# Two attention layers, each with a top-two mixture of experts

A Trainium2 kernel in raw Bass, and a series of changes to it. Each change is traced through the code, then its result is given.

The kernel runs two transformer layers over 8192 tokens, held as 64 tiles of 128 in `XN`, with residuals in `RS`. In each layer `route` computes a slot for each of a token's two experts, `scatter` sends rows of `XN` to DRAM by indirect DMA from the Pool queue, and `experts` runs slices of 256 rows through triple-buffered weights and rows. Layer 1 attention builds operands in `prep1`, row maxima in `maxima` and writes results back to `XN` in `post1`, interleaved as generators over 32 batches. Ordering is written by hand: `Queue.sig` counts one per instruction, `Lane` counts 16 per DMA, and later instructions wait on the returned (semaphore, count) tokens. `barrier()` makes every queue in `engines` wait for the last count of all queues and lanes.

## The inputs

The reference program's inputs, by name, type and shape:

~~~text
L0_attn_x: float32 [32, 256, 128]
L0_attn_Wq1: float32 [128, 128]
L0_attn_Wk1: float32 [128, 128]
L0_attn_Wq2: float32 [128, 128]
L0_attn_Wk2: float32 [128, 128]
L0_attn_Wv: float32 [128, 128]
L0_attn_Wout: float32 [128, 128]
L0_ffn_gate_w: float32 [128, 8]
L0_ffn_bias: float32 [8]
L0_ffn_up_w: float32 [8, 128, 512]
L0_ffn_up_b: float32 [8, 512]
L0_ffn_down_w: float32 [8, 512, 128]
L0_ffn_down_b: float32 [8, 128]
L0_ffn_sw_up: float32 [128, 512]
L0_ffn_sb_up: float32 [512]
L0_ffn_sw_down: float32 [512, 128]
L0_ffn_sb_down: float32 [128]
L1_attn_q_w: float32 [128, 128]
L1_attn_k_w: float32 [128, 128]
L1_attn_v_w: float32 [128, 128]
L1_attn_o_w: float32 [128, 128]
L1_attn_o_b: float32 [128]
L1_attn_unity_scale: float32 []
L1_ffn_wg: float32 [128, 8]
L1_ffn_w1: float32 [8, 128, 512]
L1_ffn_b1: float32 [8, 512]
L1_ffn_w2: float32 [8, 512, 128]
L1_ffn_b2: float32 [8, 128]
~~~

## The kernel

This version passes the check below. Parts that the changes do not touch are left out, as marked.

~~~python
from contextlib import ExitStack
import concourse.bass as bass
from concourse import mybir
F32 = mybir.dt.float32
BF16 = mybir.dt.bfloat16
I32 = mybir.dt.int32
ALU = mybir.AluOpType
ACT = mybir.ActivationFunctionType
AX = mybir.AxisListType
P = 128
T = 8192
NT = T // P
NB = 32
E = 8
C = 128
HID = 512
SL = 256
NX0 = 2 * T // SL + E - 1
NX1 = 2 * T // SL
CAP = 2048
QSLOT = [0, 0, 1, 1, 0, 2]
KSLOT = [0, 1, 0, 1, 2, 0]
NEG = -1.0e30
class Queue:
    def __init__(self, engine, sem):
        self.engine, self.sem, self.n, self.waited = engine, sem, 0, {}
    def wait(self, *tokens):
        for t in tokens:
            if t is None:
                continue
            sem, count = t
            if self.waited.get(sem.name, 0) < count:
                self.waited[sem.name] = count
                self.engine.wait_ge(sem, count)
    def do(self, f, *tokens):
        self.wait(*tokens)
        f(self.engine)
    def sig(self, f, *tokens):
        self.wait(*tokens)
        self.n += 1
        f(self.engine).then_inc(self.sem, 1)
        return self.sem, self.n
    def dma(self, lane, f, *tokens):
        self.wait(*tokens)
        lane.n += 16
        f(self.engine).then_inc(lane.sem, 16)
        return lane.sem, lane.n
    def last(self):
        return (self.sem, self.n) if self.n else None
class Lane:
    def __init__(self, sem):
        self.sem, self.n = sem, 0
    def last(self):
        return (self.sem, self.n) if self.n else None
def view(ap, off, dims):
    return bass.AP(tensor=ap.tensor, offset=ap.offset + off, ap=[list(ap.ap[0])] + [list(d) for d in dims])
def bcast(ap, axis, n):
    v = ap.unsqueeze(axis)
    shape = list(v.shape)
    shape[axis] = n
    return v.to_broadcast(shape)
def program(nc, a, out):
    with ExitStack() as ctx:
        build(nc, a, out, ctx)
def build(nc, a, out, ctx):
    def sbx(stack, name, shape, dt=F32):
        return stack.enter_context(nc.sbuf_tensor("s_" + name, shape, dt))
    def sb(name, shape, dt=F32):
        return sbx(ctx, name, shape, dt)
    def sem(name):
        return ctx.enter_context(nc.semaphore(name))
# ... lines 72 to 74 left out
    lanes = []
    def lane(name):
        x = Lane(sem("l_" + name))
        lanes.append(x)
        return x
    def barrier():
        ends = [q.last() for q in engines] + [x.last() for x in lanes]
        for q in engines:
            q.wait(*[t for t in ends if t is not None and t[0] is not q.sem], q.last())
    PS = [ctx.enter_context(nc.psum_tensor(f"ps{k}", [P, 512], F32)) for k in range(8)]
    xd0 = nc.dram_tensor("xd0", (NX0 * SL, C), F32, kind="Internal").ap()
    yd0 = nc.dram_tensor("yd0", (NX0 * SL, C), F32, kind="Internal").ap()
    xd1 = nc.dram_tensor("xd1", (NX1 * SL + 2 * T, C), F32, kind="Internal").ap()
    yd1 = nc.dram_tensor("yd1", (NX1 * SL, C), F32, kind="Internal").ap()
    XN = sb("XN", [P, NT, C])
    XT = sb("XT", [P, T])
    RS = sb("RS", [P, NT, C])
# ... lines 92 to 97 left out
    LG = sb("LG", [P, NT, E])
# ... lines 99 to 121 left out
    def layer_norm(i0, n, src, ready, w6):
        for k in range(n):
            t = dve.sig(lambda e, k=k: e.bn_stats(w6[:, k, :], src[:, k, :]), ready)
            t2 = dve.sig(lambda e, k=k: e.bn_aggr(mv[:, i0 + k, :], w6[:, k, :]), t)
        return t2
    def rsq(i0, n, t2, tmp):
        t3 = dve.sig(lambda e: e.tensor_scalar(tmp[:, 0:n], mv[:, i0:i0 + n, 1], 1e-5, None, ALU.add), t2)
        return pool.sig(lambda e: e.tensor_tensor(rstd[:, i0:i0 + n], tmp[:, 0:n],
                                                  pw[:, 0:1].to_broadcast([P, n]), ALU.pow), t3, teps)
    def normalise(i0, n, src, t4, *more):
        for k in range(n):
            t = dve.sig(lambda e, k=k: e.tensor_scalar(XN[:, i0 + k, :], src[:, k, :], mv[:, i0 + k, 0:1],
                                                       rstd[:, i0 + k:i0 + k + 1], ALU.subtract, ALU.mult),
                        t4, *more)
        return t
# ... lines 137 to 171 left out
    def route(st, sc, tsc, layer):
        nm = f"r{layer}"
        O = sbx(st, nm + "O", [P, 2, NT, E])
# ... lines 175 to 182 left out
        SA = sbx(st, nm + "SA", [P, 2 * NT, E])
        SB = sbx(st, nm + "SB", [P, 2 * NT, E])
        TS = sbx(st, nm + "TS", [P, 2 * NT, E])
# ... lines 186 to 229 left out
        if layer == 0:
            b64 = big[:, :, 0:64]
            t = dve.sig(lambda e: e.tensor_tensor(b64, bcast(iota256, 1, E), bcast(cnt, 2, 64), ALU.is_lt), tpos)
            t = dve.sig(lambda e: e.tensor_reduce(base[:, 0, :], b64, AX.X, ALU.add), t)
            t = dve.sig(lambda e: e.tensor_copy(base[:, 1, :], base[:, 0, :]), t)
# ... lines 235 to 239 left out
        else:
            bs = eoff
        t = dve.sig(lambda e: e.tensor_tensor(ex[:], O2, bcast(bs, 1, 2 * NT), ALU.mult), t, tpos)
        t = dve.sig(lambda e: e.tensor_reduce(sf[:], ex[:], AX.X, ALU.add), t)
        fl = slots[:].rearrange("p k i -> p (k i)")
        if layer == 0:
            t = dve.sig(lambda e: e.tensor_tensor(sf[:], sf[:], pos[:], ALU.add), t)
            tsl = dve.sig(lambda e: e.tensor_copy(fl, sf[:]), t)
            tgs = dve.sig(lambda e: e.tensor_copy(gslot[:].rearrange("p k i -> p (k i)"), sf[:]), t)
            return O, base, big, tsl, tgs, tw, to, t
        v = c1[:].rearrange("p i e -> p (i e)")[:, 0:2 * NT]
        g = s2[:].rearrange("p i e -> p (i e)")[:, 0:2 * NT]
# ... lines 252 to 262 left out
        t = dve.sig(lambda e: e.tensor_tensor(h, h, g, ALU.add), t)
        tsl = dve.sig(lambda e: e.tensor_copy(fl, h), t)
        return O, base, big, tsl, tgs, tw, to, t
    barrier()
    ph.close()
    ph = ExitStack()
    SC = sbx(ph, "SC", [P, NT, E])
    DB = sbx(ph, "DB", [P, 16, C])
    Wd = sbx(ph, "Wd", [P, NT, E])
    WT = sbx(ph, "WT", [P, 4, P])
    idxw = sbx(ph, "idxw", [P, 72], I32)
    UB = sbx(ph, "UB", [P, 72, 4])
    upb = sbx(ph, "upb", [P, E, 4])
    rt = ExitStack()
    lw = lane("w")
    tdbz = pool.sig(lambda e: e.memset(DB[:], 0.0))
    for q in range(16):
        tdb = act.dma(lw, lambda e, q=q: e.dma_start(DB[8 * q:8 * q + 8, q, :], a["down_b"]), tdbz)
    tupb = act.dma(lw, lambda e: e.dma_start(upb[:], a["up_b"].rearrange("e (p j) -> p e j", j=4)))
    tdb = tupb
    t = dve.sig(lambda e: e.tensor_tensor(SC[:], PS[2][:].rearrange("p (i e) -> p i e", e=E), bcast(bias8[:], 1, NT), ALU.add), tlg, tconst)
    t = act.sig(lambda e: e.activation(SC[:], SC[:], ACT.Exp, scale=-1.0), t)
    t = dve.sig(lambda e: e.tensor_scalar(SC[:], SC[:], 1.0, None, ALU.add), t)
    t = dve.sig(lambda e: e.reciprocal(SC[:], SC[:]), t)
    O, base, big, tsl, tgs, tw, to, tfin = route(rt, SC, t, 0)
    lsc = lane("scatter")
    def scatter(xd, order, ln, *tokens):
        for i in order:
            for k in range(2):
                t = pool.dma(ln, lambda e, i=i, k=k: e.indirect_dma_start(
                    out=xd, out_offset=bass.IndirectOffsetOnAxis(ap=slots[:, k, i:i + 1], axis=0),
                    in_=XN[:, i, :], in_offset=None), *tokens)
        return t
    tscat = scatter(xd0, range(NT), lsc, tsl, tzero)
    t = dve.sig(lambda e: e.tensor_tensor(big[:], bcast(tix, 1, E), bcast(base[:, 1, :], 2, 72), ALU.is_ge), tfin)
    eid = SC[:].rearrange("p i e -> p (i e)")[:, 0:72]
    oh = SC[:].rearrange("p i e -> p (i e)")[:, 72:144]
    ixf = SC[:].rearrange("p i e -> p (i e)")[:, 144:216]
    t = dve.sig(lambda e: e.tensor_reduce(eid, big[:].rearrange("p e i -> p i e"), AX.X, ALU.add), t)
    te = dve.sig(lambda e: e.tensor_scalar(eid, eid, float(E - 1), None, ALU.min), t)
    t = dve.sig(lambda e: e.tensor_scalar(ixf, eid, float(P), pcol, ALU.mult, ALU.add), te)
    tidx = dve.sig(lambda e: e.tensor_copy(idxw[:], ixf), t)
    t = te
    tub = dve.sig(lambda e: e.memset(UB[:], 0.0))
    ub2 = big[:].rearrange("p e i -> p (e i)")[:, 0:288].rearrange("p (i j) -> p i j", j=4)
    for q in range(E):
        t = dve.sig(lambda e, q=q: e.tensor_scalar(oh, eid, float(q), None, ALU.is_equal), te, tub)
        t = dve.sig(lambda e, q=q: e.tensor_tensor(ub2, bcast(oh, 2, 4), bcast(upb[:, q, :], 1, 72), ALU.mult), t, tupb)
        tub = dve.sig(lambda e: e.tensor_tensor(UB[:], UB[:], ub2, ALU.add), t)
    tO = dve.sig(lambda e: e.tensor_tensor(O[:], O[:], bcast(wgt[:], 3, E), ALU.mult), tw, tfin)
    tWd = dve.sig(lambda e: e.tensor_tensor(Wd[:], O[:, 0, :, :], O[:, 1, :, :], ALU.add), tO)
    for q in range(4):
# ... lines 315 to 320 left out
    H = [sbx(fs, f"H{k}", [P, 4, 512]) for k in range(2)]
    swu = sbx(fs, "swu", [P, HID])
    swd = sbx(fs, "swd", [P, 4, C])
    sbu = sbx(fs, "sbu", [P, 4])
    sbd = sbx(fs, "sbd", [P, C])
    lf = lane("f")
    sp.dma(lf, lambda e: e.dma_start(swu[:], a["sw_up"]), *barrier_lite)
    sp.dma(lf, lambda e: e.dma_start(swd[:], a["sw_down"].rearrange("(p j) n -> p j n", j=4)))
    sp.dma(lf, lambda e: e.dma_start(sbu[:], a["sb_up"].rearrange("(p j) -> p j", j=4)))
    tsw = sp.dma(lf, lambda e: e.dma_start(sbd[:], a["sb_down"].partition_broadcast(P)))
    act.wait(*barrier_lite)
    up_free = [None] * 4
    dn_free = [None] * 2
    h_ready = {}
    h_free = [None, None]
    def shared_up(g):
        for j in range(4):
            t = pe.sig(lambda e, j=j: e.matmul(PS[j][:], view(swu[:], j, [[4, P]]), XT[:, g * 512:(g + 1) * 512],
                                               start=True, stop=True), tsw, up_free[j], tWT)
            up_free[j] = act.sig(lambda e, j=j: e.activation(H[g % 2][:, j, :], PS[j][:], ACT.Gelu, bias=sbu[:, j:j + 1]),
                                 t, h_free[g % 2], tsw)
        h_ready[g] = up_free[3]
    def shared_down(g):
        pb = PS[4 + g % 2]
        for c in range(4):
            i = 4 * g + c
            o = pb[:, c * P:(c + 1) * P]
            pe.do(lambda e, o=o, i=i: e.matmul(o, WT[:, i // 16, :], DB[:, i % 16, :], start=True, stop=False),
                  h_ready[g], dn_free[g % 2], tdb)
            for j in range(4):
                f = lambda e, o=o, j=j, c=c: e.matmul(o, H[g % 2][:, j, c * P:(c + 1) * P], swd[:, j, :],
                                                      start=False, stop=(j == 3))
                t = pe.sig(f)
        h_free[g % 2] = t
        dn_free[g % 2] = dve.sig(lambda e: e.tensor_tensor(
            RS[:, 4 * g:4 * g + 4, :], pb[:].rearrange("p (c n) -> p c n", c=4), bcast(sbd[:], 1, 4), ALU.add), t)
    shared_up(0)
    for g in range(1, 16):
# ... lines 359 to 361 left out
    def experts(st, n, xd, yd, wload, bias, func, obias, rows_ready, first):
        NWB = 3
        W = [sbx(st, f"W{n}_{k}", [P, 2, 512]) for k in range(NWB)]
        X = [sbx(st, f"X{n}_{k}", [P, 2, C]) for k in range(3)]
        XG = [sbx(st, f"XG{n}_{k}", [P, SL]) for k in range(2)]
        HH = [sbx(st, f"HH{n}_{k}", [P, 4, SL]) for k in range(2)]
        Y = [sbx(st, f"Y{n}_{k}", [P, 2, C]) for k in range(2)]
        lW = [lane(f"W{n}_{k}") for k in range(NWB)]
        lX = [lane(f"X{n}_{k}") for k in range(3)]
        lY = [lane(f"Y{n}_{k}") for k in range(2)]
        xr = xd[0:n * SL, :].rearrange("(i t p) c -> i p t c", p=P, t=2)
        yr = yd.rearrange("(i t p) c -> i p t c", p=P, t=2)
        wt, wuse, xt_, xuse, tpf, xg, xguse, hr, huse, yo = {}, {}, {}, {}, {}, {}, {}, {}, {}, {}
        wkey = {}
        def load(i):
            key = wload.key(i)
            if key not in wt:
                b = len(wt) % NWB
                wt[key] = (b, wload.load(i, W[b], lW[b], first, wuse.get(b)))
            wkey[i] = wt[key]
            xt_[i] = sp.dma(lX[i % 3], lambda e: e.dma_start(X[i % 3][:], xr[i]), rows_ready, first, xuse.get(i % 3))
        def turn(i):
            pb = PS[6 + i % 2]
            for t_ in range(2):
                t = pe.sig(lambda e, t_=t_: e.transpose(pb[:, t_ * P:(t_ + 1) * P], X[i % 3][:, t_, :], ident[:]),
                           xt_[i], tpf.get(i % 2))
            xuse[i % 3] = t
            xg[i] = tpf[i % 2] = dve.sig(lambda e: e.tensor_copy(XG[i % 2][:], pb[:, 0:SL]), t, xguse.get(i % 2))
        def up(i):
            b, tw_ = wkey[i]
            for j in range(4):
                w = wload.up(W[b], j)
                t = pe.sig(lambda e, j=j, w=w: e.matmul(PS[j][:, 0:SL], w, XG[i % 2][:], start=True, stop=True),
                           tw_, xg[i], up_free[j])
                f = lambda e, j=j: e.activation(HH[i % 2][:, j, :], PS[j][:, 0:SL], func, bias=bias(i, j))
                up_free[j] = act.sig(f, t, huse.get(i % 2), wload.bias_ready)
            xguse[i % 2] = t
            hr[i] = up_free[3]
# ... lines 400 to 428 left out
    class Gathered:
        bias_ready = tub
        n = [0]
        def key(self, i):
            return i
        def load(self, i, W, ln, *tokens):
            for h, src in ((0, a["up_w"].rearrange("e c i -> (e c) i")),
                           (1, a["down_w"].rearrange("e (p j) n -> (e p) (j n)", j=4))):
                t = pool.dma(ln, lambda e, h=h, src=src: e.indirect_dma_start(
                    out=W[:, h, :], out_offset=None, in_=src,
                    in_offset=bass.IndirectOffsetOnAxis(ap=idxw[:, i:i + 1], axis=0)), tidx, *tokens)
            return t
        def up(self, W, j):
            return view(W[:, 0, :], j, [[4, P]])
# ... lines 443 to 454 left out
    VM = [sbx(at, f"VM{k}", [P, 2 * 1024 + 64]) for k in range(2)]
    PQ = [sbx(at, f"PQ{k}", [P, 2, 3, 512], BF16) for k in range(2)]
    RT = [sbx(at, "RT", [P, 512])] * 2
    RQ = [sbx(at, f"RQ{k}", [P, 256]) for k in range(2)]
    RR = [sbx(at, f"RR{k}", [P, 256]) for k in range(2)]
    S1 = [sbx(at, f"S1{k}", [P, 384]) for k in range(3)]
    PP = [sbx(at, f"PP{k}", [P, 384]) for k in range(3)]
    YT = [sbx(at, "YT", [P, 256])] * 2
    XB = [sbx(at, "XB", [P, 2, C])] * 2
    YG = [sbx(at, "YG", [P, 2, 2, C])] * 2
    U = [sbx(at, "U", [P, 2, C])] * 2
    EX = [sbx(at, "EX", [P, 2, C])] * 2
    SX = [sbx(at, "SX", [P, 2, C])] * 2
# ... lines 468 to 590 left out
    def step(g):
        for x in g:
            next(x, None)
    def drain(gs):
        for x in gs:
            for _ in x:
                pass
    drain([prep0(0)])
    side = []
    for b in range(NB):
# ... lines 601 to 603 left out
        def pv(h):
            G, hh = h // 8, h % 8
            o = PS[4][64 * G:64 * G + 64, :]
            v = lambda c: VM[s][:, c * 1024 + G * 512 + hh * 64:c * 1024 + G * 512 + hh * 64 + 64]
            pe.sig(lambda e: e.matmul(o[:, 0:256], v(0), PP[h % 3][:, 0:256], start=(hh == 0), stop=False,
                                      skip_group_check=True), tp_[h], vm_ready[b], yt_free[0])
            t = pe.sig(lambda e: e.matmul(o[:, 128:256], v(1), PP[h % 3][:, 256:384], start=False, stop=(hh == 7),
                                          skip_group_check=True))
            use["PP", h % 3] = t
            return t
        for h in range(16):
            g, ah = h // 2, h % 2
            for m in range(2):
                pb = PS[2 * m + h % 2]
                K, Q = K6[s][ah], Q6[s]
# ... lines 619 to 627 left out
            sel = w[:].rearrange("p (b q) -> p b q", b=3)[:, 0:3:2, :]
            tm = pool.sig(lambda e, sel=sel: e.affine_select(out=sel, in_=sel, pattern=[[0, 2], [1, 128]], compare_op=ALU.is_ge,
                                                             fill=0.0, base=0, channel_multiplier=-1), ta)
            tp_[h] = dve.sig(lambda e, w=w, h=h: e.tensor_tensor(PP[h % 3][:], PS[2 + h % 2][:, 0:384], w[:], ALU.mult),
# ... lines 632 to 648 left out
    SC = sbx(rt, "SC1", [P, NT, E])
    mx = sbx(rt, "mx", [P, NT])
    tsm1 = act.dma(lc, lambda e: e.dma_start(small1[:], a["c_tok"]))
    t = dve.sig(lambda e: e.tensor_reduce(mx[:], LG[:], AX.X, ALU.max))
    t = dve.sig(lambda e: e.tensor_tensor(SC[:], LG[:], bcast(mx[:], 2, E), ALU.subtract), t)
    t = act.sig(lambda e: e.activation(SC[:], SC[:], ACT.Exp), t)
    t = dve.sig(lambda e: e.tensor_reduce(mx[:], SC[:], AX.X, ALU.add), t)
    t = dve.sig(lambda e: e.reciprocal(mx[:], mx[:]), t)
    t = dve.sig(lambda e: e.tensor_tensor(SC[:], SC[:], bcast(mx[:], 2, E), ALU.mult), t)
    t5 = act.sig(lambda e: e.activation(scl[:, 1:2], scl[:, 0:1], ACT.Exp, scale=-1.0))
    t5 = dve.sig(lambda e: e.tensor_scalar(scl[:, 1:2], scl[:, 1:2], 1.0, None, ALU.add), t5)
    t5 = dve.sig(lambda e: e.reciprocal(scl[:, 1:2], scl[:, 1:2]), t5)
    tscl = dve.sig(lambda e: e.tensor_scalar(scl[:, 0:1], scl[:, 1:2], 8.0 ** -0.5, None, ALU.mult), t5)
    _, _, _, tsl, tgs, tw, to, tfin = route(rt, SC, t, 1)
    ends = [pe.last(), act.last(), dve.last(), tsm1]
    barrier()
    rt.close()
    tscat_of = [scatter(xd1, range(8 * q, 8 * q + 8), lane(f"scatter{q}"), tsl, tzero) for q in range(8)]
    at = ExitStack()
    W1 = sbx(at, "W1", [P, 3, P])
    OW = sbx(at, "OW", [64, 2, P])
    OB = sbx(at, "OB", [P, C])
    BC = sbx(at, "BC", [P, 64])
    MQ = sbx(at, "MQ", [P, 2, P], BF16)
    AUG = sbx(at, "AUG", [P, 16, P], BF16)
    MVt = [sbx(at, f"MV{k}", [P, 256], BF16) for k in range(2)]
    XC = [sbx(at, "XC", [P, 4, P])] * 2
    Q6 = [sbx(at, f"Q7{k}", [P, 8, 256], BF16) for k in range(2)]
    K6 = [[sbx(at, f"K7{k}{h}", [P, 8, 512], BF16) for h in range(2)] for k in range(2)]
    VW = 4 * 2 * 576 + 64
    VM = [sbx(at, f"VN{k}", [P, VW]) for k in range(2)]
    PQ = [sbx(at, "PR", [P, 3, 768], BF16)] * 2
    R1 = sbx(at, "R1", [P, 768])
    MM = [sbx(at, f"MM{k}", [P, 2, 16]) for k in range(2)]
    MR = [sbx(at, f"MR{k}", [P, 2, 16]) for k in range(2)]
    MS = [[sbx(at, f"MS{k}{h}", [P, P], BF16) for h in range(2)] for k in range(2)]
    PP = [sbx(at, f"PX{k}", [P, 512]) for k in range(3)]
    BRD = sbx(at, "BRD", [P, 512])
    RD, BS, YS = BRD, BRD[0:64, :], BRD[0:64, :]
    la = lane("b")
    for d, s_ in ((W1[:], a["w1a"].rearrange("c (m n) -> c m n", m=3)), (OW[:], a["o_w"].rearrange("(g p) n -> p g n", g=2)),
                  (OB[:], a["o_b"].partition_broadcast(P)), (BC[:], a["c_bc"]), (MQ[:], a["c_mq"].rearrange("p (h n) -> p h n", h=2)),
                  (AUG[:], a["c_aug"].rearrange("p (h n) -> p h n", h=16)),
                  (MVt[0][0:64, :], a["c_mv"]), (MVt[1][0:64, :], a["c_mv"])):
        tcb = sp.dma(la, lambda e, d=d, s_=s_: e.dma_start(d, s_))
    tz = []
    for k in range(2):
        for x in (Q6[k], K6[k][0], K6[k][1], VM[k], MS[k][0], MS[k][1]) + (XC[0],) * (1 - k):
            t = dve.sig(lambda e, x=x: e.memset(x[:], 0.0))
    for k in range(2):
        for q in range(8):
            t1 = dve.sig(lambda e, k=k, q=q: e.memset(view(VM[k][:], q * 576 + 64, [[73, 8], [1, 1]]), 1.0), t)
    tz = t1
    lst = [lane(f"su{k}") for k in range(2)]
    st_ready, vm_ready, attn_done, s1done, mv_ready = {}, {}, {}, {}, {}
    use = {}
    def prep1(b):
        s = b % 2
        x0 = b * 256
        src = XT[:]
        X = XC[s][:].rearrange("p q n -> p (q n)")
        pool.sig(lambda e: e.tensor_copy(view(X, 0, [[128, 4], [1, 64]]), view(src, x0, [[0, 4], [4, 64]])), tz, use.get("XC"))
        for q in range(4):
            lo, n = max(64 * q - 8, 0), 20 - 2 * (q in (0, 3))
            o = 128 * q + 64 + (6 if q == 0 else 0)
            t = pool.sig(lambda e, o=o, lo=lo, n=n: e.tensor_copy(view(X, o, [[3, n], [1, 3]]), view(src, x0 + lo + 1, [[4, n], [1, 3]])))
        txc = t
        yield
        tk = pe.sig(lambda e: e.matmul(PS[5][:], W1[:, 1, :], X, start=True, stop=True), txc, tcb, use.get("P5"))
        tq = pe.sig(lambda e: e.matmul(PS[7][:, 0:256], W1[:, 0, :], XT[:, x0:x0 + 256], start=True, stop=True), use.get("P7"))
        yield
        ends = []
        th = []
        for o, n, pb, t in ((256, 512, PS[5], tk), (0, 256, PS[7], tq)):
            th.append(act.sig(lambda e, o=o, n=n, pb=pb: e.copy(PQ[s][:, 0, o:o + n], pb[:, 0:n]), t, use.get("PQ")))
        t1 = []
        for x, (o, n, pb, t) in enumerate(((256, 512, PS[5], tk), (0, 256, PS[7], tq))):
            t1.append(dve.sig(lambda e, o=o, n=n, pb=pb: e.tensor_tensor(R1[:, o:o + n], pb[:, 0:n], PQ[s][:, 0, o:o + n], ALU.subtract),
                              th[x], use.get("R1")))
        use["P5"], use["P7"] = t1
        yield
        tv = None
        for q in range(4):
            tv = pe.sig(lambda e, q=q: e.matmul(PS[5][:, q * P:(q + 1) * P], XC[s][:, q, :], W1[:, 2, :], start=True, stop=True), use["P5"])
        use["XC"] = tv
        for q in range(4):
            dst = view(VM[s][:], q * 1152, [[576, 2], [80, 8], [1, 8]])
            sr = PS[5][:, q * P:(q + 1) * P].rearrange("p (g h d) -> p g h d", g=2, h=8)
            t = act.sig(lambda e, dst=dst, sr=sr: e.copy(dst, sr), tv, attn_done.get(b - 2), tz)
        vm_ready[b] = use["P5"] = t
        yield
        tm = act.sig(lambda e: e.copy(PQ[s][:, 1, :], R1[:]), *t1)
        tl = dve.sig(lambda e: e.tensor_tensor(PQ[s][:, 2, :], R1[:], PQ[s][:, 1, :], ALU.subtract), tm)
        use["R1"] = tl
        free = [attn_done.get(b - 2), tz]
        for kind, slotmap in ((0, QSLOT), (1, KSLOT)):
            o, n = ((0, 256), (256, 512))[kind]
            for h in range(2):
                for p_ in range(6):
                    dst = (Q6[s] if kind == 0 else K6[s][h])[64 * h + 8 * p_:64 * h + 8 * p_ + 8, :, :]
                    sr = PQ[s][64 * h:64 * h + 64, slotmap[p_]:slotmap[p_] + 1, o:o + n]
                    t = sp.dma(lst[s], lambda e, d=dst, s_=sr: e.dma_start(d, s_), tl, *free)
        st_ready[b] = use["PQ"] = t
        yield
    def maxima(b):
        s = b % 2
        n_ = 0
        for hf in range(2):
            for hq in range(4):
                pb = PS[n_ % 2]
                pe.sig(lambda e, pb=pb, hf=hf: e.matmul(pb[:], identb[:], bcast(MQ[:, hf, :], 1, 4), start=True, stop=False,
                                                        skip_group_check=True), st_ready[b], tcb, use.get(("PS", n_ % 2)))
                for x in range(4):
                    h = 4 * hq + x
                    for q2 in range(2):
                        qb = 2 * hf + q2
                        t = pe.sig(lambda e, pb=pb, h=h, x=x, q2=q2, qb=qb: e.matmul(
                            pb[64 * q2:64 * q2 + 64, x * P:(x + 1) * P], Q6[s][:, h // 2, qb * 64:qb * 64 + 64],
                            K6[s][h % 2][:, h // 2, qb * P:(qb + 1) * P], start=False, stop=(x == 3), skip_group_check=True))
                tm = use["PS", n_ % 2] = dve.sig(lambda e, pb=pb, hf=hf, hq=hq: e.tensor_reduce(
                    MM[s][:, hf, 4 * hq:4 * hq + 4], pb[:].rearrange("p (x n) -> p x n", x=4), AX.X, ALU.max), t, use.get(("MM", s)))
                n_ += 1
                yield
        t = dve.sig(lambda e: e.tensor_scalar(MM[s][:], MM[s][:], -1.0, None, ALU.mult), tm)
        for part in range(3):
            for hf in range(2):
                o = MS[s][hf][:, 64 + 16 * part:80 + 16 * part]
                cur = MM[s] if part % 2 == 0 else MR[s]
                nxt = MR[s] if part % 2 == 0 else MM[s]
                th = dve.sig(lambda e, o=o, cur=cur, hf=hf: e.tensor_copy(o, cur[:, hf, :]), t, use.get(("MS", s)))
                if part < 2:
                    tn_ = dve.sig(lambda e, o=o, cur=cur, nxt=nxt, hf=hf: e.tensor_tensor(nxt[:, hf, :], cur[:, hf, :], o, ALU.subtract), th)
            if part < 2:
                t = tn_
        use["MM", s] = th
        yield
        for hf in range(2):
            t = pe.sig(lambda e, hf=hf: e.transpose(PS[6][:, hf * 64:hf * 64 + 64].bitcast(BF16), MS[s][hf][:], identb[:]), th, use.get("P6"))
        use["MS", s] = t
        mv_ready[b] = use["P6"] = act.sig(lambda e: e.copy(MVt[s][64:128, :], PS[6][64:128, 0:128].bitcast(BF16)), t, attn_done.get(b - 2))
        yield
    def post1(b, tpv):
        t = dve.sig(lambda e: e.reciprocal(RD[64:72, :], PS[4][64:72, :]), tpv, use.get("RD"))
        tb_ = pe.sig(lambda e: e.matmul(PS[6][0:64, :], BC[64:72, :], RD[64:72, :], start=True, stop=True), t, use.get("P6"), tcb)
        use["RD"] = tb_
        tc_ = use["P6"] = act.sig(lambda e: e.copy(BS, PS[6][0:64, :]), tb_, use.get("YS"))
        ty = dve.sig(lambda e: e.tensor_tensor(YS, PS[4][0:64, :], BS, ALU.mult), tc_, use.get("YS"))
        use["BS"] = use["P4"] = ty
        yield
        for c in range(2):
            for G in range(2):
                t = pe.sig(lambda e, c=c, G=G: e.matmul(PS[7][:, c * P:(c + 1) * P], YS[:, G * 256 + c * P:G * 256 + (c + 1) * P],
                                                        OW[:, G, :], start=(G == 0), stop=(G == 1)), ty, use.get("P7"))
        use["YS"] = t
        use["P7"] = dve.sig(lambda e: e.tensor_tensor(XN[:, 2 * b:2 * b + 2, :], PS[7][:, 0:256].rearrange("p (c n) -> p c n", c=2),
                                                      bcast(OB[:], 1, 2), ALU.add), t, tscat_of[b // 4], tcb)
        yield
    drain([prep1(0)])
    drain([maxima(0), prep1(1)])
    side = []
    for b in range(NB):
        s = b % 2
        gens = side + ([maxima(b + 1)] if b + 1 < NB else [])
        late = [prep1(b + 2)] if b + 2 < NB else []
        te_ = {}
        def pv(g):
            for x in range(2):
                h = 2 * g + x
                G, hh = h // 8, h % 8
                for qb in range(4):
                    v = VM[s][:, qb * 1152 + G * 576 + hh * 72:qb * 1152 + G * 576 + hh * 72 + 72]
                    t = pe.sig(lambda e, x=x, G=G, hh=hh, qb=qb, v=v: e.matmul(
                        PS[4][0:72, G * 256 + qb * 64:G * 256 + qb * 64 + 64], v, PP[g % 3][:, x * 256 + qb * 64:x * 256 + qb * 64 + 64],
                        start=(hh == 0 and qb == 0), stop=(hh == 7), skip_group_check=True), te_[g], vm_ready[b], use.get("P4"))
            use["PP", g % 3] = t
            return t
        for g in range(8):
            pb = PS[2 + g % 2]
            for x in range(2):
                h = 2 * g + x
                o = pb[:, x * 256:(x + 1) * 256]
                pe.sig(lambda e, o=o, h=h: e.matmul(o, AUG[:, h, :], MVt[s][:], start=True, stop=False, skip_group_check=True),
                       mv_ready[b], tcb, use.get(("PS", 2 + g % 2)))
                for qb in range(4):
                    t = pe.sig(lambda e, pb=pb, x=x, qb=qb: e.matmul(
                        pb[:, x * 256 + qb * 64:x * 256 + qb * 64 + 64], K6[s][x][:, g, qb * P:(qb + 1) * P],
                        Q6[s][:, g, qb * 64:qb * 64 + 64], start=False, stop=True, skip_group_check=True), st_ready[b])
            te_[g] = use["PS", 2 + g % 2] = act.sig(lambda e, pb=pb, g=g: e.activation(PP[g % 3][:], pb[:], ACT.Exp, scale=scl[:, 0:1]),
                                                    t, use.get(("PP", g % 3)), tscl)
# ... lines 838 to 850 left out
    at.close()
    es = ExitStack()
    b1s = sbx(es, "b1s", [P, E, 4])
    b2s = sbx(es, "b2s", [P, E, C])
    lb = lane("bb")
    sp.dma(lb, lambda e: e.dma_start(b1s[:], a["b1"].rearrange("e (p j) -> p e j", j=4)))
    tb2 = sp.dma(lb, lambda e: e.dma_start(b2s[:], a["b2"].partition_broadcast(P)))
    class Static:
        bias_ready = tb2
        def key(self, i):
            return i // (CAP // SL)
        def load(self, i, W, ln, *tokens):
            x = self.key(i)
            act.dma(ln, lambda e: e.dma_start(W[:, 0, :], a["w1"][x]), *tokens)
            return act.dma(ln, lambda e: e.dma_start(W[:, 1, :], a["w2"][x].rearrange("(p j) n -> p (j n)", j=4)))
        def up(self, W, j):
            return view(W[:, 0, :], j, [[4, P]])
    up_free = [None] * 4
    dn_free = [None] * 2
    ty1 = experts(es, NX1, xd1, yd1, Static(), lambda i, j: b1s[:, i // 8, j:j + 1], ACT.Relu, lambda i: b2s[:, i // 8, :], None, None)
    barrier()
    es.close()
    fn = ExitStack()
    YG = [sbx(fn, f"ZG{k}", [P, 2, 2, C]) for k in range(4)]
    U = [sbx(fn, f"ZU{k}", [P, 2, C]) for k in range(4)]
    EX = [sbx(fn, f"ZE{k}", [P, 2, C]) for k in range(4)]
    lyg = [lane(f"zg{k}") for k in range(4)]
    lo = lane("out")
    ov = out.rearrange("(i p) c -> p i c", p=P)
    use = {}
    def fin(b):
        s = b % 4
        for c in range(2):
            for k in range(2):
                tg = pool.dma(lyg[s], lambda e, c=c, k=k: e.indirect_dma_start(
                    out=YG[s][:, c, k, :], out_offset=None, in_=yd1,
                    in_offset=bass.IndirectOffsetOnAxis(ap=gslot[:, k, 2 * b + c:2 * b + c + 1], axis=0)), use.get(("YG", s)))
        yield
# ... lines 889 to 901 left out
        t = dve.sig(lambda e: e.tensor_scalar(EX[s][:], EX[s][:], 1.0, None, ALU.add), te)
        t = dve.sig(lambda e: e.reciprocal(EX[s][:], EX[s][:]), t)
        t = dve.sig(lambda e: e.tensor_tensor(U[s][:], U[s][:], EX[s][:], ALU.mult), t, t0)
        use["EX", s] = t
        t = dve.sig(lambda e: e.tensor_tensor(RS[:, 2 * b:2 * b + 2, :], RS[:, 2 * b:2 * b + 2, :], U[s][:], ALU.add), t)
        use["U", s] = t
        sp.dma(lo, lambda e: e.dma_start(ov[:, 2 * b:2 * b + 2, :], RS[:, 2 * b:2 * b + 2, :]), t)
        yield
    gens = []
    for b in range(NB):
        gens.append(fin(b))
        step(gens[-4:])
    drain(gens)
    barrier()
    fn.close()
def _constants():
    import numpy as np
    f = np.float32
    c = {"c_ident": np.eye(P, dtype=f), "c_ones": np.ones((P, P), f), "c_low": np.triu(np.ones((P, P), f), 1)}
    sm = np.zeros((P, 160), f)
    sm[:, 0:8] = 8 - np.arange(8)
    sm[:, 8:72] = 256 * np.arange(64)
    sm[:, 72:144] = np.arange(72)
    sm[:, 144] = np.arange(P)
    sm[:, 146:154] = CAP * np.arange(8)
    c["c_small"] = sm
    c["c_tok"] = np.tile(NX1 * SL + np.arange(2 * NT, dtype=f) * P, (P, 1)).astype(f)
    import ml_dtypes
    bf = ml_dtypes.bfloat16
    inv = (f(1.0) / np.power(f(10000.0), np.arange(0, 8, 2, dtype=f) / f(8))).astype(f)
    fr = np.arange(256, dtype=f)[:, None] * inv[None, :]
    co = np.cos(fr).astype(bf).astype(f)
    si = np.sin(fr).astype(bf).astype(f)
    r = np.arange(P)
    d = (r % 64) // 8
    cs = np.zeros((P, 512), f)
    cs[:, 0:256] = co.T[d % 4]
    cs[:, 256:] = si.T[d % 4] * np.where(d < 4, f(1), f(-1))[:, None]
    c["c_cs"] = cs
    bc = np.zeros((P, 64), f)
    for h in range(8):
        bc[64 + h, 8 * h:8 * h + 8] = 1
    c["c_bc"] = bc
    key = np.full((4, P), -10**6)
    for q in range(4):
        key[q, 0:64] = 4 * np.arange(64)
        w = 64 * q - 8 + np.array([x for x in range(80) if x % 4])
        key[q, 64:124] = np.where((w >= 0) & (w < 256), w, -10**6)
    mq = np.zeros((P, 2, P), f)
    mk = np.zeros((64, 4, 64), f)
    for q in range(4):
        qs = 64 * q + np.arange(64)
        ok = (np.arange(P)[None, :] < 64) | (np.abs(qs[:, None] - key[q][None, :]) <= 8)
        m = np.where(ok, f(0), f(NEG))
        mq[64 * (q % 2):64 * (q % 2) + 64, q // 2, :] = m
        mk[:, q, :] = m.T[64:128]
    c["c_mq"] = mq.reshape(P, 2 * P).astype(bf)
    c["c_mv"] = mk.reshape(64, 256).astype(bf)
    aug = np.zeros((P, 16, P), f)
    for h in range(16):
        aug[np.arange(64), h, 64 + np.arange(64)] = 1
        for p_ in range(3):
            aug[64 + 16 * p_ + h, h, :] = 1
    c["c_aug"] = aug.reshape(P, 16 * P).astype(bf)
    return c
def _order():
    return [(2 * (r % 8) + r // 64) * 8 + (r % 64) // 8 for r in range(P)]
def kernel(**inputs):
    import numpy as np
    import concourse.bacc as bacc
    from concourse import mybir as mb
    from concourse.bass_utils import run_bass_kernel_spmd
    g = {k: np.asarray(v) for k, v in inputs.items()}
    perm = np.array(_order())
    swap = (perm // 8) * 8 + (perm % 8 + 4) % 8
    mats = []
    for n in ("Wq1", "Wk1", "Wq2", "Wk2"):
        w = g["L0_attn_" + n].T
        mats += [w[:, perm], w[:, swap]]
    mats += [g["L0_attn_Wv"].T, g["L0_attn_Wout"].T]
    arrays = {
        "x": g["L0_attn_x"].reshape(T, C),
        "w0": np.concatenate(mats, axis=1),
        "g0": g["L0_ffn_gate_w"], "bias": g["L0_ffn_bias"],
        "up_w": g["L0_ffn_up_w"], "up_b": g["L0_ffn_up_b"], "down_w": g["L0_ffn_down_w"], "down_b": g["L0_ffn_down_b"],
        "sw_up": g["L0_ffn_sw_up"], "sb_up": g["L0_ffn_sb_up"], "sw_down": g["L0_ffn_sw_down"], "sb_down": g["L0_ffn_sb_down"],
        "w1a": np.concatenate([g["L1_attn_q_w"][:, perm], g["L1_attn_k_w"][:, perm], g["L1_attn_v_w"]], axis=1),
        "o_w": g["L1_attn_o_w"], "o_b": g["L1_attn_o_b"], "us": np.stack([g["L1_attn_unity_scale"].reshape(())] * 2),
        "g1": g["L1_ffn_wg"], "w1": g["L1_ffn_w1"], "b1": g["L1_ffn_b1"], "w2": g["L1_ffn_w2"], "b2": g["L1_ffn_b2"],
    }
# ... lines 992 to 994 left out
    aps = {k[3:]: nc.dram_tensor(k, v.shape, mb.dt.from_np(v.dtype), kind="ExternalInput").ap() for k, v in arrays.items()}
    out = nc.dram_tensor("out_0", (T, C), mb.dt.float32, kind="ExternalOutput").ap()
    program(nc, aps, out)
    r = run_bass_kernel_spmd(nc, [arrays], core_ids=[0])
    return r.results[0]["out_0"].reshape(NB, 256, C)
~~~

## The check

Each version is built for the chip and then run in the instruction-level simulator with its race detector on. The run must end, and the outputs must be finite and agree with the reference within bounds. A version can fail by a data race (a PSUM bank conflict among them), a semaphore race, a deadlock, NaN or inf, wrong values, a read of memory that it has not written, or a refusal by the build. The simulator fills memory that was never written with NaN and refuses most reads of bytes that still belong to an earlier tile.

## Change 1, to the kernel above

~~~diff
--- before.py
+++ after.py
@@ -286,14 +286,14 @@
     t = dve.sig(lambda e: e.reciprocal(SC[:], SC[:]), t)
     O, base, big, tsl, tgs, tw, to, tfin = route(rt, SC, t, 0)
     lsc = lane("scatter")
-    def scatter(xd, order, ln, *tokens):
+    def scatter(xd, order, *tokens):
         for i in order:
             for k in range(2):
-                t = pool.dma(ln, lambda e, i=i, k=k: e.indirect_dma_start(
+                t = pool.dma(lsc, lambda e, i=i, k=k: e.indirect_dma_start(
                     out=xd, out_offset=bass.IndirectOffsetOnAxis(ap=slots[:, k, i:i + 1], axis=0),
                     in_=XN[:, i, :], in_offset=None), *tokens)
         return t
-    tscat = scatter(xd0, range(NT), lsc, tsl, tzero)
+    tscat = scatter(xd0, range(NT), tsl, tzero)
     t = dve.sig(lambda e: e.tensor_tensor(big[:], bcast(tix, 1, E), bcast(base[:, 1, :], 2, 72), ALU.is_ge), tfin)
     eid = SC[:].rearrange("p i e -> p (i e)")[:, 0:72]
     oh = SC[:].rearrange("p i e -> p (i e)")[:, 72:144]
@@ -663,7 +663,10 @@
     ends = [pe.last(), act.last(), dve.last(), tsm1]
     barrier()
     rt.close()
-    tscat_of = [scatter(xd1, range(8 * q, 8 * q + 8), lane(f"scatter{q}"), tsl, tzero) for q in range(8)]
+    tscat_of = []
+    for i in range(NT):
+        tscat_of.append(scatter(xd1, [i], tsl, tzero))
+    tscat = tscat_of[-1]
     at = ExitStack()
     W1 = sbx(at, "W1", [P, 3, P])
     OW = sbx(at, "OW", [64, 2, P])
@@ -693,7 +696,7 @@
         tcb = sp.dma(la, lambda e, d=d, s_=s_: e.dma_start(d, s_))
     tz = []
     for k in range(2):
-        for x in (Q6[k], K6[k][0], K6[k][1], VM[k], MS[k][0], MS[k][1]) + (XC[0],) * (1 - k):
+        for x in (Q6[k], K6[k][0], K6[k][1], VM[k], XC[k], MS[k][0], MS[k][1]):
             t = dve.sig(lambda e, x=x: e.memset(x[:], 0.0))
     for k in range(2):
         for q in range(8):
@@ -801,7 +804,7 @@
                                                         OW[:, G, :], start=(G == 0), stop=(G == 1)), ty, use.get("P7"))
         use["YS"] = t
         use["P7"] = dve.sig(lambda e: e.tensor_tensor(XN[:, 2 * b:2 * b + 2, :], PS[7][:, 0:256].rearrange("p (c n) -> p c n", c=2),
-                                                      bcast(OB[:], 1, 2), ALU.add), t, tscat_of[b // 4], tcb)
+                                                      bcast(OB[:], 1, 2), ALU.add), t, tscat_of[2 * b + 1], tcb)
         yield
     drain([prep1(0)])
     drain([maxima(0), prep1(1)])
@@ -867,7 +870,7 @@
             return view(W[:, 0, :], j, [[4, P]])
     up_free = [None] * 4
     dn_free = [None] * 2
-    ty1 = experts(es, NX1, xd1, yd1, Static(), lambda i, j: b1s[:, i // 8, j:j + 1], ACT.Relu, lambda i: b2s[:, i // 8, :], None, None)
+    ty1 = experts(es, NX1, xd1, yd1, Static(), lambda i, j: b1s[:, i // 8, j:j + 1], ACT.Relu, lambda i: b2s[:, i // 8, :], tscat, None)
     barrier()
     es.close()
     fn = ExitStack()
~~~

All scatters now count on the single lane `lsc`, with one `tscat_of` token per tile used by `post1` and `experts`, and the zeroing loop clears `XC[k]` on both passes. Two things are to be checked: whether the two memsets of the buffer behind `XC` are ordered by a wait, and whether an intermediate `lsc` count proves the scatters reading `XN` tiles `2b` and `2b+1` complete.

`XC = [sbx(at, "XC", [P, 4, P])] * 2` makes one buffer under two names, so `XC[0]` and `XC[1]` are the same bytes. Each pass issues seven memsets through `dve.sig` with no token, and `XC[k]` is the fifth. The last wait on that queue comes from `barrier()`, ahead of both passes. The second write of `XC` follows the first by seven Vector instructions with no wait between, so the two writes are unsynchronised. Both store 0.0, and the Pool copies into `XC` wait on `tz`, so a chip would keep the same zeros; the race detector's rule is what breaks.

The first layer leaves `lsc` at 128 × 16 = 2048, and entry `2 * b + 1` is count 2112 + 64b out of 4096. Every scatter adds sixteen separate engine increments, and `scatter` puts no wait on `lsc` between its DMAs, so increments of later scatters can fill an earlier one's count. That is a second fault. The memsets stand ahead of every `post1` write on the Vector queue, so the write to `XC` is met first.

Verdict: it fails with a data race.

Result: the version failed with a data race.

~~~text
RaceCondition: Single-core race (core 0)
WRITE(s_XC) without proper synchronization with prior op WRITE(s_XC) which is DVE instruction #2080, but this WRITE is only synchronized with DVE instructions through #2075.
Prior Instruction I-18929 : DVE Memset out=[dt.float32@s_XC_set:[[512, 128], [1, 512]]] mode=Const constant=0  update:S[q_dve]++1
Current Instruction I-18936 : DVE Memset out=[dt.float32@s_XC_set:[[512, 128], [1, 512]]] mode=Const constant=0  update:S[q_dve]++1
~~~

## Change 2, to the kernel above

This one passes the check and is taken as given; a later change starts from it.

~~~diff
--- before.py
+++ after.py
@@ -687,9 +687,9 @@
     RD, BS, YS = BRD, BRD[0:64, :], BRD[0:64, :]
     la = lane("b")
     for d, s_ in ((W1[:], a["w1a"].rearrange("c (m n) -> c m n", m=3)), (OW[:], a["o_w"].rearrange("(g p) n -> p g n", g=2)),
-                  (OB[:], a["o_b"].partition_broadcast(P)), (BC[:], a["c_bc"]), (MQ[:], a["c_mq"].rearrange("p (h n) -> p h n", h=2)),
-                  (AUG[:], a["c_aug"].rearrange("p (h n) -> p h n", h=16)),
-                  (MVt[0][0:64, :], a["c_mv"]), (MVt[1][0:64, :], a["c_mv"])):
+                  (OB[:], a["o_b"].partition_broadcast(P)), (BC[:], a["c_bc"]), (MQ[:], a["c_mq"].bitcast(BF16).rearrange("p (h n) -> p h n", h=2)),
+                  (AUG[:], a["c_aug"].bitcast(BF16).rearrange("p (h n) -> p h n", h=16)),
+                  (MVt[0][0:64, :], a["c_mv"].bitcast(BF16)), (MVt[1][0:64, :], a["c_mv"].bitcast(BF16))):
         tcb = sp.dma(la, lambda e, d=d, s_=s_: e.dma_start(d, s_))
     tz = []
     for k in range(2):
~~~

## Change 3, to the kernel above

This one passes the check and is taken as given; some later changes start from it.

~~~diff
--- before.py
+++ after.py
@@ -867,7 +867,7 @@
             return view(W[:, 0, :], j, [[4, P]])
     up_free = [None] * 4
     dn_free = [None] * 2
-    ty1 = experts(es, NX1, xd1, yd1, Static(), lambda i, j: b1s[:, i // 8, j:j + 1], ACT.Relu, lambda i: b2s[:, i // 8, :], None, None)
+    ty1 = experts(es, NX1, xd1, yd1, Static(), lambda i, j: b1s[:, i // 8, j:j + 1], ACT.Relu, lambda i: b2s[:, i // 8, :], tscat, None)
     barrier()
     es.close()
     fn = ExitStack()
~~~

## Change 4, on top of change 3

~~~diff
--- before.py
+++ after.py
@@ -286,14 +286,14 @@
     t = dve.sig(lambda e: e.reciprocal(SC[:], SC[:]), t)
     O, base, big, tsl, tgs, tw, to, tfin = route(rt, SC, t, 0)
     lsc = lane("scatter")
-    def scatter(xd, order, ln, *tokens):
+    def scatter(xd, order, *tokens):
         for i in order:
             for k in range(2):
-                t = pool.dma(ln, lambda e, i=i, k=k: e.indirect_dma_start(
+                t = pool.dma(lsc, lambda e, i=i, k=k: e.indirect_dma_start(
                     out=xd, out_offset=bass.IndirectOffsetOnAxis(ap=slots[:, k, i:i + 1], axis=0),
                     in_=XN[:, i, :], in_offset=None), *tokens)
         return t
-    tscat = scatter(xd0, range(NT), lsc, tsl, tzero)
+    tscat = scatter(xd0, range(NT), tsl, tzero)
     t = dve.sig(lambda e: e.tensor_tensor(big[:], bcast(tix, 1, E), bcast(base[:, 1, :], 2, 72), ALU.is_ge), tfin)
     eid = SC[:].rearrange("p i e -> p (i e)")[:, 0:72]
     oh = SC[:].rearrange("p i e -> p (i e)")[:, 72:144]
@@ -663,7 +663,10 @@
     ends = [pe.last(), act.last(), dve.last(), tsm1]
     barrier()
     rt.close()
-    tscat_of = [scatter(xd1, range(8 * q, 8 * q + 8), lane(f"scatter{q}"), tsl, tzero) for q in range(8)]
+    tscat_of = []
+    for i in range(NT):
+        tscat_of.append(scatter(xd1, [i], tsl, tzero))
+    tscat = tscat_of[-1]
     at = ExitStack()
     W1 = sbx(at, "W1", [P, 3, P])
     OW = sbx(at, "OW", [64, 2, P])
@@ -801,7 +804,7 @@
                                                         OW[:, G, :], start=(G == 0), stop=(G == 1)), ty, use.get("P7"))
         use["YS"] = t
         use["P7"] = dve.sig(lambda e: e.tensor_tensor(XN[:, 2 * b:2 * b + 2, :], PS[7][:, 0:256].rearrange("p (c n) -> p c n", c=2),
-                                                      bcast(OB[:], 1, 2), ALU.add), t, tscat_of[b // 4], tcb)
+                                                      bcast(OB[:], 1, 2), ALU.add), t, tscat_of[2 * b + 1], tcb)
         yield
     drain([prep1(0)])
     drain([maxima(0), prep1(1)])
~~~

Both layers' scatters now count on one lane `lsc`, with a token per tile in `tscat_of`, `post1` waiting on entry `2 * b + 1`, and `tscat` reassigned to the last entry. Two things are to be checked: whether the final `tscat` orders every `xd1` write before the `X` loads, and whether each intermediate `lsc` count proves all earlier scatters have finished reading `XN`.

The first layer's 128 scatters bring `lsc` to 2048, and the second layer's 128 bring it to 4096. `tscat_of[-1]` is the token for 4096, the sum of every increment, and `experts` receives it as `rows_ready`. A wait for the full sum cannot pass until each engine of each DMA has posted, so the loads of `X` follow all writes of `xd1`. This place holds.

`post1` waits on entry `2 * b + 1`, which is 2048 + 32 × (2b + 2). For `b = 28` that is 3904, while tiles 58 to 63 can still add 192. `scatter` issues its DMAs with no wait on `lsc` between them, so these share one semaphore in flight. The page "DMA: Bandwidth & Descriptors" of the Trainium skill states that each of 16 engines posts its own +1 and that a later DMA's early completions can fill an earlier one's count. The Vector wait can thus be met by increments of tiles 58 to 63 while an engine still reads tile 56 or 57 of `XN`. The wait on `lsc` has two possible causes, and the write to `XN` may run too early.

Verdict: it fails with a semaphore race.

Result: the version failed with a semaphore race.

~~~text
SemaphoreRace: DVE (I-29715) waits for semaphore $116 l_scatter >= 3904, which can be met by Pool (I-18874) (incremented it to 3872), Pool (I-18877) (incremented it to 3888), Pool (I-18880) (incremented it to 3904) and also by Pool (I-18910) (incremented it to 4064), Pool (I-18913) (incremented it to 4080), Pool (I-18916) (incremented it to 4096): on hardware the wait may pass after either.
~~~

## Change 5, on top of change 2

~~~diff
--- before.py
+++ after.py
@@ -914,6 +914,13 @@
     drain(gens)
     barrier()
     fn.close()
+def _bf16(x):
+    import numpy as np
+    u = np.ascontiguousarray(x, np.float32).view(np.uint32)
+    return ((u + 0x7FFF + ((u >> 16) & 1)) >> 16).astype(np.uint16)
+def _rounded(x):
+    import numpy as np
+    return (_bf16(x).astype(np.uint32) << 16).view(np.float32)
 def _constants():
     import numpy as np
     f = np.float32
@@ -926,12 +933,10 @@
     sm[:, 146:154] = CAP * np.arange(8)
     c["c_small"] = sm
     c["c_tok"] = np.tile(NX1 * SL + np.arange(2 * NT, dtype=f) * P, (P, 1)).astype(f)
-    import ml_dtypes
-    bf = ml_dtypes.bfloat16
     inv = (f(1.0) / np.power(f(10000.0), np.arange(0, 8, 2, dtype=f) / f(8))).astype(f)
     fr = np.arange(256, dtype=f)[:, None] * inv[None, :]
-    co = np.cos(fr).astype(bf).astype(f)
-    si = np.sin(fr).astype(bf).astype(f)
+    co = _rounded(np.cos(fr))
+    si = _rounded(np.sin(fr))
     r = np.arange(P)
     d = (r % 64) // 8
     cs = np.zeros((P, 512), f)
@@ -955,14 +960,14 @@
         m = np.where(ok, f(0), f(NEG))
         mq[64 * (q % 2):64 * (q % 2) + 64, q // 2, :] = m
         mk[:, q, :] = m.T[64:128]
-    c["c_mq"] = mq.reshape(P, 2 * P).astype(bf)
-    c["c_mv"] = mk.reshape(64, 256).astype(bf)
+    c["c_mq"] = _bf16(mq.reshape(P, 2 * P))
+    c["c_mv"] = _bf16(mk.reshape(64, 256))
     aug = np.zeros((P, 16, P), f)
     for h in range(16):
         aug[np.arange(64), h, 64 + np.arange(64)] = 1
         for p_ in range(3):
             aug[64 + 16 * p_ + h, h, :] = 1
-    c["c_aug"] = aug.reshape(P, 16 * P).astype(bf)
+    c["c_aug"] = _bf16(aug.reshape(P, 16 * P))
     return c
 def _order():
     return [(2 * (r % 8) + r // 64) * 8 + (r % 64) // 8 for r in range(P)]
~~~

The bf16 rounding of host constants moves from `ml_dtypes` to `_bf16` and `_rounded`, so `c_mq`, `c_mv` and `c_aug` become uint16 arrays. Two things are to be checked: whether the uint16 DRAM tensors reach `MQ`, `AUG` and `MVt` as bf16 values through the bitcast loads, and whether the integer rounding gives correct bf16 patterns for every constant, `NEG` included.

`_bf16` ends in `.astype(np.uint16)`, so `c_mq`, `c_mv` and `c_aug` are declared as uint16 DRAM tensors through `mb.dt.from_np`. The Trainium skill's page "DMA: Bandwidth & Descriptors" says that a DMA whose source and destination types differ must be issued from GpSimd, and these loads run on `sp`. The version it starts from reads all three through `.bitcast(BF16)`, so the source is bf16 of equal width and shape, like `MQ`, `AUG` and `MVt`. The bytes move without a cast.

The rounding adds 0x7FFF plus bit 16 and drops the low 16 bits, which is round to nearest with ties to even. 0 gives 0x0000, and 1 is 0x3F800000 and gives 0x3F80. `NEG` is 0xF149F2CA: bit 16 is 1, the sum is 0xF14A72CA, and the result 0xF14A is finite and does not overflow 32 bits. Cosines and sines have magnitude at most 1, far below overflow with either sign. `_rounded` shifts the pattern back up and views it as float32, so `co` and `si` keep shape 256 × 4 and type. Every constant is right.

Verdict: it passes the check.

Result: the version passed the check.

## Change 6, on top of change 3

~~~diff
--- before.py
+++ after.py
@@ -286,14 +286,14 @@
     t = dve.sig(lambda e: e.reciprocal(SC[:], SC[:]), t)
     O, base, big, tsl, tgs, tw, to, tfin = route(rt, SC, t, 0)
     lsc = lane("scatter")
-    def scatter(xd, order, ln, *tokens):
+    def scatter(xd, order, *tokens):
         for i in order:
             for k in range(2):
-                t = pool.dma(ln, lambda e, i=i, k=k: e.indirect_dma_start(
+                t = pool.dma(lsc, lambda e, i=i, k=k: e.indirect_dma_start(
                     out=xd, out_offset=bass.IndirectOffsetOnAxis(ap=slots[:, k, i:i + 1], axis=0),
                     in_=XN[:, i, :], in_offset=None), *tokens)
         return t
-    tscat = scatter(xd0, range(NT), lsc, tsl, tzero)
+    tscat = scatter(xd0, range(NT), tsl, tzero)
     t = dve.sig(lambda e: e.tensor_tensor(big[:], bcast(tix, 1, E), bcast(base[:, 1, :], 2, 72), ALU.is_ge), tfin)
     eid = SC[:].rearrange("p i e -> p (i e)")[:, 0:72]
     oh = SC[:].rearrange("p i e -> p (i e)")[:, 72:144]
@@ -663,7 +663,10 @@
     ends = [pe.last(), act.last(), dve.last(), tsm1]
     barrier()
     rt.close()
-    tscat_of = [scatter(xd1, range(8 * q, 8 * q + 8), lane(f"scatter{q}"), tsl, tzero) for q in range(8)]
+    tscat_of = []
+    for i in range(NT):
+        tscat_of.append(scatter(xd1, [i], tsl, tzero))
+    tscat = tscat_of[-1]
     at = ExitStack()
     W1 = sbx(at, "W1", [P, 3, P])
     OW = sbx(at, "OW", [64, 2, P])
~~~

Both layers' scatters now share lane `lsc`, `tscat_of` holds one token per tile rather than per eight tiles, and `post1` keeps its index `b // 4`. Two things are to be checked: whether `tscat_of[b // 4]` covers the scatters reading `XN` tiles `2b` and `2b+1`, and whether an intermediate count on `lsc` proves that the scatters issued up to it have completed.

`tscat_of` now has 64 entries, and entry n is the `lsc` count 2048 + 32 × (n + 1). `post1` still indexes it by `b // 4`, which runs from 0 to 7 over 32 batches, so its largest wait is 2304, the count after tiles 0 to 7. For `b = 28` the wait is entry 7, but `XN` tiles 56 and 57 are read by scatters that bring `lsc` to 3904. The write's other tokens are the matmul `t` and the constant load `tcb`. That matmul depends on Pool copies queued behind the scatters, but issuing a DMA does not complete it. The Vector write to `XN[:, 2 * b:2 * b + 2, :]` is not ordered after the DMA reads of those tiles, which is a data race on `XN`.

Every scatter posts 16 separate increments, and `scatter` puts no wait on `lsc` between them, so an intermediate `lsc` count need not prove that the scatters issued up to it have completed. The short index is a fault of its own, since it leaves the late tiles uncovered even where 2304 is read as exact.

Verdict: it fails with a data race.

Result: the version failed with a data race.

~~~text
RaceCondition: Single-core race (core 0)
WRITE(s_XN) without proper synchronization with prior op READ(s_XN) that updates l_scatter to 3872, but this WRITE only waited on l_scatter >= 3856. The prior op is SDMA packets on SWDGE queue 0 (qPoolDynamic) engines 0,1,2,3,4,5,6,7,8,9,10,11,12,13,14,15 (#511 on engine 0).
Prior Instruction I-18874 :  PL DMACopy out=[dt.float32@xd1_set:[[128, 32768], [1, 128]]] in=[dt.float32@s_XN_set+7168:[[8192, 128], [1, 128]], dt.int32@s_slots_set+120:[[128, 128], [1, 1]], R[Pool_last_index_18872]] queue=qPoolDynamic mode=Copy oob_is_err=True cce_op=AluOpType.bypass single_packet=False ant_dge_precooked=False  update:S[l_scatter]+=16
[cut]
~~~

## Change 7, on top of change 5

~~~diff
--- before.py
+++ after.py
@@ -933,10 +933,12 @@
     sm[:, 146:154] = CAP * np.arange(8)
     c["c_small"] = sm
     c["c_tok"] = np.tile(NX1 * SL + np.arange(2 * NT, dtype=f) * P, (P, 1)).astype(f)
+    import ml_dtypes
+    bf = ml_dtypes.bfloat16
     inv = (f(1.0) / np.power(f(10000.0), np.arange(0, 8, 2, dtype=f) / f(8))).astype(f)
     fr = np.arange(256, dtype=f)[:, None] * inv[None, :]
-    co = _rounded(np.cos(fr))
-    si = _rounded(np.sin(fr))
+    co = np.cos(fr).astype(bf).astype(f)
+    si = np.sin(fr).astype(bf).astype(f)
     r = np.arange(P)
     d = (r % 64) // 8
     cs = np.zeros((P, 512), f)
~~~

The cosine and sine tables `co` and `si` are rounded through `ml_dtypes.bfloat16` again, while `c_mq`, `c_mv` and `c_aug` keep `_bf16`. Two things are to be checked: whether `co` and `si` come out as float32 tables with the bf16-rounded values `c_cs` needs, and whether the uint16 constants agree with the `bitcast(BF16)` loads of `MQ`, `AUG` and `MVt`.

`fr` is a 256 × 4 float32 array, so `np.cos(fr)` and `np.sin(fr)` are float32. `.astype(bf)` rounds each value to bfloat16 and `.astype(f)` widens it again without change, so `co` and `si` are float32 tables holding bf16-rounded values. `co.T[d % 4]` is 128 × 256, which fills `cs[:, 0:256]`, and the signed sine fills the other half. `import ml_dtypes` and `bf` are placed inside `_constants` above both uses, so the names resolve. `_rounded` loses its callers, while `_bf16` keeps three calls in `_constants`.

`c_mq`, `c_mv` and `c_aug` still come from `_bf16` as uint16 arrays of 128 × 256, 64 × 256 and 128 × 2048. The loads in the version it starts from read them through `.bitcast(BF16)`, 2 bytes to 2 bytes, so the element counts stay and the `sp` DMAs see bf16 on both sides, with no cast asked of a hardware-generated DMA. Their contents are 0, 1 and `NEG`, whose rounded pattern 0xF14A is a finite bf16 number. The masks and selectors reach `MQ`, `AUG` and `MVt` unchanged.

Verdict: it passes the check.

Result: the version passed the check.

## Change 8, to the kernel above

~~~diff
--- before.py
+++ after.py
@@ -335,7 +335,7 @@
     h_free = [None, None]
     def shared_up(g):
         for j in range(4):
-            t = pe.sig(lambda e, j=j: e.matmul(PS[j][:], view(swu[:], j, [[4, P]]), XT[:, g * 512:(g + 1) * 512],
+            t = pe.sig(lambda e, j=j: e.matmul(PS[j][:], swu[:, j * P:(j + 1) * P], XT[:, g * 512:(g + 1) * 512],
                                                start=True, stop=True), tsw, up_free[j], tWT)
             up_free[j] = act.sig(lambda e, j=j: e.activation(H[g % 2][:, j, :], PS[j][:], ACT.Gelu, bias=sbu[:, j:j + 1]),
                                  t, h_free[g % 2], tsw)
~~~

The stationary operand in `shared_up` becomes the contiguous slice of 128 `swu` columns starting at `j * P` instead of every fourth column starting at `j`. Two things are to be checked: whether partition `p` of `H[g % 2][:, j, :]` holds the hidden unit that row `p` of `swd[:, j, :]` multiplies, and whether `sbu[:, j:j + 1]` supplies that same unit's bias.

`swu` is loaded straight from `a["sw_up"]`, so its column index is the hidden unit. With the slice `swu[:, j * P:(j + 1) * P]`, partition `p` of `PS[j]`, and so of `H[g % 2][:, j, :]`, holds unit 128j + p. `swd` is loaded by `"(p j) n -> p j n"` with `j=4`, so `swd[p, j, :]` is row 4p + j. `shared_down` contracts the two over `p`. The indices agree only where 127j = 3p, which is `j = 0, p = 0` and `j = 3, p = 127`: 2 of 512 units meet their own row, and the other 510 are multiplied by another unit's row.

`sbu` is loaded by `"(p j) -> p j"`, so `sbu[:, j:j + 1]` gives partition `p` the bias of unit 4p + j. The same 510 units receive another unit's bias before `ACT.Gelu`.

The slice has 128 columns and every token is unchanged, so shapes and ordering hold. The sums stay finite and are written to `RS`, the buffer that `fin` adds to and stores to `out`. The output has wrong values.

Verdict: it gives wrong values.

Result: the version gave wrong values.

~~~text
output 0 (32, 256, 128): relative error 6.820e-02 (under 2e-2 is asked for); farthest at (19, 227, 83): -3.4948840141296387 for -1.9237329959869385
~~~
